# A change to a kernel

A Trainium2 kernel in raw Bass. Each change is traced through the code before it is run; then its result is given, and at the end why.

## The inputs

From the reference program:

~~~python
kernel_name = 'mk_gnn_resnorm_d4_gnn_r16_14e615'
~~~

The reference program's inputs, by name, type and shape:

~~~text
x: float32 [3125, 128]
src: int32 [53125]
dst: int32 [53125]
edge_attr_64: float32 [53125, 64]
edge_type_4: int32 [53125]
edge_weight: float32 [53125]
node_type_3: int32 [3125]
L0_gnn_W_R: float32 [4, 256, 128]
L0_gnn_b_R: float32 [4, 128]
L0_gnn_W_Q: float32 [4, 128, 128]
L0_gnn_b_Q: float32 [4, 128]
L0_gnn_W_K: float32 [4, 128, 128]
L0_gnn_b_K: float32 [4, 128]
L0_gnn_W_V: float32 [4, 128, 128]
L0_gnn_b_V: float32 [4, 128]
L0_gnn_a_w: float32 [256, 1]
L0_gnn_a_b: float32 [1]
L1_gnn_W1: float32 [320, 128]
L1_gnn_b1: float32 [128]
L1_gnn_W2: float32 [128, 128]
L1_gnn_b2: float32 [128]
L1_gnn_Wn: float32 [128, 128]
L1_gnn_bn: float32 [128]
L1_gnn_gamma: float32 [128]
L1_gnn_beta: float32 [128]
L2_gnn_global_context: float32 [64]
L2_gnn_Wk: float32 [3, 128, 128]
L2_gnn_Wq: float32 [3, 128, 128]
L2_gnn_Wv: float32 [3, 128, 128]
L2_gnn_rel_att: float32 [8, 16, 16]
L2_gnn_rel_msg: float32 [8, 16, 16]
L2_gnn_rel_pri: float32 [8]
L2_gnn_Wa: float32 [3, 128, 128]
L2_gnn_skip: float32 [3]
L2_gnn_ln_g: float32 [128]
L2_gnn_ln_b: float32 [128]
L2_gnn_film_w: float32 [64, 256]
L2_gnn_film_b: float32 [256]
~~~

## The kernel

This version passes the check below. Parts that the changes do not touch are left out, as marked.

~~~python
from contextlib import ExitStack
import concourse.bass as bass
from concourse import mybir
from concourse.alu_op_type import AluOpType as ALU
ACT = mybir.ActivationFunctionType
AX = mybir.AxisListType
F32 = mybir.dt.float32
I32 = mybir.dt.int32
P = 128
N = 3125
D = 128
E = 53125
J = 4
GE = J * P
Q = -(-E // GE)
T = Q * J
R = 4
H, DH = 8, 16
# ... lines 19 to 21 left out
K4 = 4
NGRP = -(-(N + 1 + P) // GE)
NP = NGRP * GE
WIN = 32
KEYS = WIN * R
# ... lines 27 to 29 left out
COPIES = 8
U = 4
def build(nc, x, src, dst, edge_attr_64, edge_type_4, edge_weight, node_type_3,
# ... lines 33 to 40 left out
    xs = [dram(f"x_layer{n}", [NP, D]) for n in range(4)]
    type_pad = dram("node_type_padded", [NP], I32)
    base_row = dram("tile_base", [T], I32)
    src_row = dram("src_padded", [T * P])
# ... lines 45 to 52 left out
    side = [dram(f"side_{c}", [N + P, D]) for c in range(COPIES)]
    def sb(name, shape, dt=F32):
        return top.enter_context(nc.sbuf_tensor(name, shape, dt))
    ident = sb("ident", [P, P])
# ... lines 57 to 62 left out
    src_t = sb("src_t", [P, T])
    w_t = sb("w_t", [P, T])
# ... lines 65 to 74 left out
    through = sb("through", [H, Q + 2])
# ... lines 76 to 79 left out
    def lay_out():
        with ExitStack() as ctx:
            def tmp(name, shape, dt=F32):
                return ctx.enter_context(nc.sbuf_tensor(name, shape, dt))
            def sem(name):
                return ctx.enter_context(nc.semaphore(name))
# ... lines 86 to 96 left out
            ps = [ctx.enter_context(nc.psum_tensor(f"lay_ps{i}", [P, J, Q], F32)) for i in range(5)]
            ps_row = ctx.enter_context(nc.psum_tensor("lay_row", [H, 2, P], F32))
# ... lines 99 to 203 left out
    def rows_of(table, g, width):
        flat = table.rearrange("(a k) f -> a (k f)", k=K4)
        return flat[bass.ds(g * P, P), :].rearrange("p (k f) -> p k f", f=width)
    def across(vector, n, parts=P):
        return vector.rearrange("(a n) -> a n", a=1).broadcast_to([parts, n])
    def scope(ctx, tag, slots=2):
        taken = []
        def sem(name):
            taken.append(nc.alloc_semaphore(f"{tag}_{name}"))
            return taken[-1]
# ... lines 214 to 217 left out
        return (lambda name, shape, dt=F32: ctx.enter_context(nc.sbuf_tensor(f"{tag}_{name}", shape, dt)),
                lambda name, shape: ctx.enter_context(nc.psum_tensor(f"{tag}_{name}", shape, F32)),
# ... lines 220 to 231 left out
    def pairs(eng, body):
        body(0, True)
        with eng.Fori(1, Q // 2) as i:
            body(i, False)
    def pipeline(eng, *stages):
        def turn(i, first=False, last=False):
            for u in range(U):
                for work, lag in stages:
                    if not (first and u < lag) and not (last and u >= lag):
                        work(U * i + (u - lag), lambda slots, n=u - lag: (n % slots, (U // slots) * i + n // slots))
        turn(0, first=True)
        with eng.Fori(1, Q // U) as i:
            turn(i)
        turn(Q // U, last=True)
    def hold(eng, semaphore, count):
        if not (isinstance(count, int) and count <= 0):
            eng.wait_ge(semaphore, count)
# ... lines 249 to 298 left out
                    def store(g):
                        sp.wait_ge(up_out, 4 * (g + 1))
                        sp.dma_start(rows_of(rel_table.rearrange("(n r) f -> n (r f)", r=R), g, R * D), up[:, :, :]).then_inc(up_st, 16)
                        sp.wait_ge(low_out, 4 * (g + 1))
                        sp.dma_start(rows_of(rel_window.rearrange("(n r) f -> n (r f)", r=R), g, R * D), low[:, :, :]).then_inc(low_st, 16)
# ... lines 304 to 368 left out
    def rel_scores(u_keys, e_t):
        with ExitStack() as ctx:
            tmp, psum, sem, pair = scope(ctx, "e0")
            S = 4
# ... lines 373 to 384 left out
                def load(q, at):
                    s, c = at(S)
                    for w in range(nw):
                        hold(sp, used[s], c * nw + w)
                        sp.nop(nofuse=True)
                        for j in range(J):
                            base = window_base([sp.engine], q, j)
                            sp.dma_start(window[:, s, j, :], rel_window[bass.ds(base * R + w * KEYS, KEYS), :]).then_inc(win_in[s], 16)
                def store(q, at):
                    s, c = at(S)
                    sp.wait_ge(rel_made[s], c + 1)
                    sp.dma_start(rel_edges[bass.ds(q, 1), :, :].rearrange("a p f -> (a p) f"),
                                 rel[:, s, :, :].rearrange("p j f -> p (j f)")).then_inc(rel_st[s], 16)
# ... lines 398 to 401 left out
                def turn(q, at, w=0):
                    s, c = at(2)
                    pe.wait_ge(marked[s], c * nw + w + 1)
                    hold(pe, copied[s], c * nw + w)
                    for j in range(J):
                        mm = pe.transpose(ps_t[s][:, j, :], onehot[:, s, j, :], ident[:, :])
                    mm.then_inc(turned[s], 1)
# ... lines 409 to 437 left out
                def mark(q, at):
                    s, c = at(2)
                    for w in range(nw):
                        hold(dve, turned[s], c * nw + w)
                        for j in range(J):
                            mk = dve.tensor_scalar(onehot[:, s, j, :], iota[:, w * KEYS:(w + 1) * KEYS],
                                                   key_t[:, bass.ds(q * J + j, 1)], None, ALU.is_equal)
                        mk.then_inc(marked[s], 1)
# ... lines 446 to 487 left out
        tmp, psum, sem, pair = scope(ctx, tag)
        ends, rows = tmp("ends", [Q, 2, n]), tmp("rows", [n, 2, Q + 2])
# ... lines 490 to 492 left out
        done, turned = sem("done"), sem("turned")
# ... lines 494 to 561 left out
            turned, step, exped = sem("turned"), sem("step"), sem("exped")
# ... lines 563 to 635 left out
    def rel_sums(agg, share):
        with ExitStack() as ctx:
            tmp, psum, sem, pair = scope(ctx, "g0")
            S = 4
# ... lines 640 to 647 left out
                def load(q, at):
                    s, c = at(2)
                    s4, c4 = at(S)
                    if not isinstance(q, int) or q >= S:
                        sp.wait_ge(used[s], (c - 1) * nw)
                    sp.dma_start(rel[:, s4, :, :].rearrange("p j f -> p (j f)"),
                                 rel_edges[bass.ds(q, 1), :, :].rearrange("a p f -> (a p) f")).then_inc(rel_in[s4], 16)
# ... lines 655 to 670 left out
                def mark(q, at, w=0):
                    s, c = at(2)
                    hold(dve, used[s], c * nw + w)
                    for j in range(J):
                        t = q * J + j
                        mk = dve.tensor_scalar(onehot[:, s, j, :], iota[:, w * KEYS:(w + 1) * KEYS], key_t[:, bass.ds(t, 1)],
                                               attn_t[:, bass.ds(t, 1)], ALU.is_equal, ALU.mult)
                    mk.then_inc(marked[s], 1)
# ... lines 679 to 688 left out
                def both(q, at):
                    for w in range(nw):
                        mark(q, at, w)
                        add(q, at, w)
# ... lines 693 to 741 left out
        dve.nop(nofuse=True)
# ... lines 743 to 873 left out
    def mark_nodes(dve, onehot, s, q, nw):
        for w in range(nw):
            mk = dve.tensor_tensor(onehot[:, s, w, :, :], iota[:, w * WIN:(w + 1) * WIN].unsqueeze(1).to_broadcast([P, J, WIN]),
                                   dl_t[:, bass.ds(q * J, J)].unsqueeze(2).to_broadcast([P, J, WIN]), ALU.is_equal)
        return mk
    def spread_nodes(act, spread, ps_t, s, nw):
        for w in range(nw):
            for j in range(J):
                cp = act.copy(spread[j * WIN:(j + 1) * WIN, s, w, j, :], ps_t[j * WIN:(j + 1) * WIN, w, :])
        return cp
    def load_windows(sp, window, s, table, q, nw, loaded):
        for j in range(J):
            base = window_base([sp.engine], q, j)
            for w in range(nw):
                sp.dma_start(window[j * WIN:(j + 1) * WIN, s, w, :], table[bass.ds(base + w * WIN, WIN), :]).then_inc(loaded, 16)
# ... lines 889 to 896 left out
    def messages(agg1):
        with ExitStack() as ctx:
            tmp, psum, sem, pair = scope(ctx, "e1")
            S = 4
# ... lines 901 to 914 left out
            staged, src_in, win_in, attr_in, marked, h_mm = (pair(n, S) for n in ("staged", "src_in", "win_in", "attr_in", "marked", "h_mm"))
            h_out, m_mm, biased, m_out, a_mm = (pair(n) for n in ("h_out", "m_mm", "biased", "m_out", "a_mm"))
            full = (E - (Q - 1) * GE) // P
            rest = E - (Q - 1) * GE - full * P
            LOADS = Q // S
            def sync_program(sp, nw):
# ... lines 921 to 926 left out
                def load(q, s, c, last=False):
                    hold(sp, h_mm[s], c)
                    sp.nop(nofuse=True)
                    if last:
                        rows = edge_attr_64[(Q - 1) * GE:(Q - 1) * GE + full * P, :]
# ... lines 932 to 934 left out
                    else:
                        rows = edge_attr_64[bass.ds(q * GE, GE), :]
# ... lines 937 to 945 left out
            def pe_program(pe, nw):
                pe.wait_ge(weights_in, 16 * (3 + J))
                def turn(q, at):
# ... lines 949 to 971 left out
                def send(q, at):
                    s, c = at(2)
                    pe.wait_ge(h_out[s], c + 1)
                    hold(pe, biased[s], c)
                    for j in range(J):
                        mm = pe.matmul(ps_m[s][:, j, :], hidden[:, s, j, :], w2[:, :], start=True, stop=True)
                    mm.then_inc(m_mm[s], 1)
                def collect(q, at):
                    s, c = at(2)
                    s4, c4 = at(S)
# ... lines 982 to 988 left out
            def act_program(act, nw):
                act.wait_ge(cleared, 2)
                def copy(q, at):
                    s, c = at(2)
                    if not isinstance(q, int) or q >= 2:
                        s4, c4 = at(S)
# ... lines 995 to 999 left out
                def hide(q, at):
                    s, c = at(2)
                    s4, c4 = at(S)
# ... lines 1003 to 1005 left out
                def send(q, at):
                    s, c = at(2)
                    act.wait_ge(biased[s], c + 1)
                    hold(act, a_mm[s], c)
                    act.activation(message[:, s, :, :], shifted[:, s, :, :], ACT.Relu).then_inc(m_out[s], 1)
                pipeline(act, (hide, 1), (copy, 0), (send, 2))
            def dve_program(dve, nw):
# ... lines 1013 to 1017 left out
                def mark(q, at):
                    s, c = at(S)
                    s2, c2 = at(2)
                    hold(dve, a_mm[s2], c2 - 1 if not isinstance(c2, int) or c2 > 1 else 0)
                    mark_nodes(dve, onehot, s, q, nw).then_inc(marked[s], 1)
# ... lines 1023 to 1049 left out
    def message_nodes(agg1):
        with ExitStack() as ctx:
            tmp, psum, sem, pair = scope(ctx, "n1")
            C = 3 * D
# ... lines 1054 to 1059 left out
            xg, r1, y, z, v, x2 = (tmp(n, [P, K4, D]) for n in ("xg", "r1", "y", "z", "v", "x2"))
            masked, xt = tmp("masked", [P, NT, K4, D]), tmp("xt", [P, NT, K4, D])
            rows = tmp("rows", [P, K4, C])
# ... lines 1063 to 1067 left out
            weights_in, x_in, parts, h_mm, rooted, vec, turned, xt_ready, tab_mm, rows_out, x_st, stored, ready, w_mm, w_out = (sem(n) for n in
                ("weights_in", "x_in", "parts", "h_mm", "rooted", "vec", "turned", "xt_ready", "tab_mm", "rows_out", "x_st", "stored", "ready", "w_mm", "w_out"))
            V = 17
            with nc.Block() as block:
# ... lines 1072 to 1076 left out
                def _(sp):
# ... lines 1078 to 1093 left out
                    def group(g, last):
# ... lines 1095 to 1107 left out
                def _(pe):
# ... lines 1109 to 1125 left out
                    def group(g, last):
# ... lines 1127 to 1143 left out
                def _(act):
# ... lines 1145 to 1160 left out
                    def group(g, last):
# ... lines 1162 to 1176 left out
                def _(dve):
# ... lines 1178 to 1185 left out
                    def group(g, last):
# ... lines 1187 to 1215 left out
    def head_scores(a_t):
        with ExitStack() as ctx:
            tmp, psum, sem, pair = scope(ctx, "e2")
            NWM = P // WIN
            S = 4
# ... lines 1221 to 1223 left out
            onehot = tmp("onehot", [P, 2, NWM, J, WIN])
            spread, window = tmp("spread", [P, 2, NWM, J, P]), tmp("window", [P, S, NWM, D])
            ps_t = [psum(f"ps_t{s}", [P, NWM, P]) for s in range(2)]
            ps_q = [psum(f"ps_q{s}", [P, J, D]) for s in range(2)]
            cleared = sem("cleared")
            staged, src_in, win_in, q_mm, multiplied, v_st = (pair(n, S) for n in ("staged", "src_in", "win_in", "q_mm", "multiplied", "v_st"))
            marked, turned, copied, reduced = (pair(n) for n in ("marked", "turned", "copied", "reduced"))
            def sync_program(sp, nw):
                def store(q, at):
                    s, c = at(S)
                    sp.wait_ge(src_in[s], 16 * J * (c + 1))
                    sp.dma_start(v_edges[bass.ds(q, 1), :, :].rearrange("a p (j f) -> (a p) j f", f=D), gathered[:, s, :, D:2 * D]).then_inc(v_st[s], 16)
                def load(q, at):
                    s, c = at(S)
                    hold(sp, q_mm[s], c)
                    sp.nop(nofuse=True)
                    load_windows(sp, window, s, q_window, q, nw, win_in[s])
# ... lines 1241 to 1243 left out
            def pe_program(pe, nw):
                def expand(q, at):
                    s, c = at(2)
                    s4, c4 = at(S)
                    pe.wait_ge(win_in[s4], 16 * J * nw * (c4 + 1))
                    pe.wait_ge(copied[s], c + 1)
                    before = (s4 + 2) % S
# ... lines 1251 to 1255 left out
                def turn(q, at):
                    s, c = at(2)
                    pe.wait_ge(marked[s], c + 1)
                    hold(pe, copied[s], c)
                    for w in range(nw):
                        mm = pe.transpose(ps_t[s][:, w, :], onehot[:, s, w, :, :].rearrange("p j n -> p (j n)"), ident[:, :])
                    mm.then_inc(turned[s], 1)
                pipeline(pe, (turn, 0), (expand, 1))
            def act_program(act, nw):
                act.wait_ge(cleared, 1)
                def copy(q, at):
                    s, c = at(2)
                    s4, c4 = at(S)
                    act.wait_ge(turned[s], c + 1)
                    before = (s4 + 2) % S
                    hold(act, q_mm[before], c4 + (1 if s4 >= 2 else 0))
                    spread_nodes(act, spread, ps_t[s], s, nw).then_inc(copied[s], 1)
                pipeline(act, (copy, 0))
            def dve_program(dve, nw):
                dve.memset(spread[:, :, :, :, :], 0.0).then_inc(cleared, 1)
                def mark(q, at):
                    s, c = at(2)
                    hold(dve, turned[s], c)
                    mark_nodes(dve, onehot, s, q, nw).then_inc(marked[s], 1)
                def score(q, at):
                    s, c = at(2)
                    s4, c4 = at(S)
# ... lines 1283 to 1306 left out
    def head_softmax(a_t):
        with ExitStack() as ctx:
            tmp, psum, sem, pair = scope(ctx, "s2")
# ... lines 1310 to 1312 left out
            turned, moved, step, exped, back, placed = (sem(n) for n in ("turned", "moved", "step", "exped", "back", "placed"))
# ... lines 1314 to 1316 left out
            with nc.Block() as block:
# ... lines 1318 to 1335 left out
                def _(act):
                    for h in range(H):
                        act.wait_ge(turned, h + 1)
                        act.copy(ex[:, h, :], ps_s[h % 2][:, :, :].rearrange("q j e -> q (j e)")).then_inc(moved, 1)
# ... lines 1340 to 1343 left out
                def _(dve):
# ... lines 1345 to 1352 left out
                    for h in range(H):
                        cp = dve.tensor_copy(val[:, h, :], ex[:, h, :]).then_inc(placed, 1)
                    dve.wait_ge(placed, H)
                    totals_v(dve, 1, False, heads(val), heads(scratch))
                    for h in range(H):
                        dve.reciprocal(scratch[:, h, :], val[:, h, :]).then_inc(placed, 1)
                    for h in range(H):
                        dve.wait_ge(placed, H + h + 1)
                        dve.tensor_tensor(val[:, h, :], ex[:, h, :], scratch[:, h, :], ALU.mult).then_inc(step, 1)
                    for h in range(H):
                        dve.wait_ge(back, h + 1)
                        dve.tensor_copy(scores[:, :, :, h].rearrange("p q j -> p j q"), ps_b[h % 2][:, :, :]).then_inc(placed, 1)
    def head_sums(a_t, agg2):
        with ExitStack() as ctx:
            tmp, psum, sem, pair = scope(ctx, "g2")
            NWM = P // WIN
            S = 4
            v, weighted = tmp("v", [P, S, J, D]), tmp("weighted", [P, 2, J, D])
            onehot = tmp("onehot", [P, 2, NWM, J, WIN])
            ps_a = [psum(f"ps_a{s}", [P, NWM, J, WIN]) for s in range(2)]
            cleared, added = sem("cleared"), sem("added")
            v_in, made, a_mm = pair("v_in", S), pair("made", S), pair("a_mm")
            def pe_program(pe, nw):
                def total(q, at):
                    s, c = at(2)
                    s4, c4 = at(S)
                    pe.wait_ge(made[s4], c4 + 1)
                    if not isinstance(q, int) or q >= 2:
                        pe.wait_ge(added, J * nw * (q - 1))
                    for w in range(nw):
                        for j in range(J):
                            mm = pe.matmul(ps_a[s][:, w, j, :], weighted[:, s, j, :], onehot[:, s, w, j, :], start=True, stop=True)
                    mm.then_inc(a_mm[s], 1)
                pipeline(pe, (total, 0))
            def dve_program(dve, nw):
                dve.memset(agg2[:, :], 0.0).then_inc(cleared, 1)
                dve.wait_ge(cleared, 1)
                def add(q, at):
                    s, c = at(2)
                    dve.wait_ge(a_mm[s], c + 1)
                    dve.nop(nofuse=True)
                    add_windows(dve, agg2, ps_a, s, q, nw, added)
                def weigh(q, at):
                    s, c = at(2)
                    s4, c4 = at(S)
                    hold(dve, a_mm[s], c)
                    dve.wait_ge(v_in[s4], 16 * (c4 + 1))
                    mark_nodes(dve, onehot, s, q, nw)
                    dve.tensor_tensor(weighted[:, s, :, :].rearrange("p j (h o) -> p (j h) o", o=DH),
                                      v[:, s4, :, :].rearrange("p j (h o) -> p (j h) o", o=DH),
                                      a_t[:, bass.ds(q * (J * H), J * H)].unsqueeze(2).to_broadcast([P, J * H, DH]), ALU.mult).then_inc(made[s4], 1)
                pipeline(dve, (weigh, 0), (add, 1))
            with nc.Block() as block:
                @block.sync
                def _(sp):
                    def load(q, at):
                        s, c = at(S)
                        hold(sp, made[s], c)
                        sp.dma_start(v[:, s, :, :].rearrange("p j f -> p (j f)"),
                                     v_edges[bass.ds(q, 1), :, :].rearrange("a p f -> (a p) f")).then_inc(v_in[s], 16)
                    pipeline(sp, (load, 0))
# ... lines 1414 to 1419 left out
    def head_nodes(agg2):
        with ExitStack() as ctx:
            tmp, psum, sem, pair = scope(ctx, "n2")
# ... lines 1423 to 1426 left out
            types, mask = tmp("types", [P, NGRP, K4], I32), tmp("mask", [P, NT, NGRP * K4])
            keep = tmp("keep", [P, NGRP * K4])
            part = tmp("part", [P, GE])
            xg, y, z, v, x3 = (tmp(n, [P, K4, D]) for n in ("xg", "y", "z", "v", "x3"))
# ... lines 1431 to 1434 left out
            weights_in, x_in, parts, h_mm, rooted, vec, pre, stored, film_mm, sig = (sem(n) for n in
                ("weights_in", "x_in", "parts", "h_mm", "rooted", "vec", "pre", "stored", "film_mm", "sig"))
            V = 20
            n_pre = 1 + NT + NT + 2 + NT
            with nc.Block() as block:
                @block.sync
                def _(sp):
# ... lines 1442 to 1447 left out
                    def group(g, last):
                        if not last:
                            sp.wait_ge(vec, V * g + 15)
                            sp.dma_start(xg[:, :, :], rows_of(xs[2], g + 1, D)).then_inc(x_in, 16)
                        sp.wait_ge(vec, V * g + V)
                        sp.dma_start(rows_of(xs[3], g, D), x3[:, :, :]).then_inc(stored, 16)
                    sp.dma_start(xg[:, :, :], rows_of(xs[2], 0, D)).then_inc(x_in, 16)
                    over_groups(sp, group)
                    sp.wait_ge(stored, 16 * NGRP)
                @block.tensor
                def _(pe):
# ... lines 1459 to 1461 left out
                    def hidden(g):
                        pe.wait_ge(parts, g + 1)
# ... lines 1464 to 1466 left out
                    def group(g, last):
                        if not last:
                            pe.wait_ge(vec, V * g + 4)
                            hidden(g + 1)
                    hidden(0)
                    over_groups(pe, group)
                @block.scalar
                def _(act):
                    act.wait_ge(weights_in, 16 * 8)
                    act.activation(alpha[:, :], skip[:, :], ACT.Sigmoid).then_inc(sig, 1)
                    def cut(g):
                        hold(act, h_mm, g)
                        act.copy(part[:, :], agg2[:, bass.ds(g * GE, GE)]).then_inc(parts, 1)
                    def group(g, last):
                        if not last:
                            cut(g + 1)
                        act.wait_ge(vec, V * g + 7)
                        act.activation(root[:, :], var_eps[:, :], ACT.Sqrt).then_inc(rooted, 1)
                        act.wait_ge(vec, V * g + 18)
                        act.activation(root[:, :], var_eps[:, :], ACT.Sqrt).then_inc(rooted, 1)
                    cut(0)
                    over_groups(act, group)
                @block.vector
                def _(dve):
                    dve.wait_ge(weights_in, 16 * 8)
                    dve.tensor_copy(context_all[:, :], context[:, 0:1].to_broadcast([CTX, P])).then_inc(pre, 1)
                    for t in range(NT):
                        dve.tensor_scalar(mask[:, t, :], types[:, :, :].rearrange("p g k -> p (g k)"), float(t), None, ALU.is_equal).then_inc(pre, 1)
# ... lines 1495 to 1505 left out
                    wide_b = lambda a: a.unsqueeze(1).to_broadcast([P, K4, D])
                    def group(g, last):
                        at = V * g
                        dve.wait_ge(h_mm, g + 1)
                        dve.wait_ge(x_in, 16 * (g + 1))
                        for k in range(K4):
                            st = dve.tensor_scalar(y[:, k, :], xg[:, k, :], keep[:, bass.ds(g * K4 + k, 1)], None, ALU.mult)
                        st.then_inc(vec, 1)
                        for t in range(NT):
                            dve.wait_ge(vec, at + 1 + t)
                            to, frm = ((z, y), (y, z), (z, y))[t]
                            for k in range(K4):
                                st = dve.scalar_tensor_tensor(out=to[:, k, :], in0=ps_h[k][:, t * D:(t + 1) * D], scalar=mask[:, t, bass.ds(g * K4 + k, 1)],
# ... lines 1519 to 1522 left out
                        dve.wait_ge(rooted, 2 * g + 1)
# ... lines 1524 to 1530 left out
                        dve.tensor_tensor(v[:, :, :], y[:, :, :], xg[:, :, :], ALU.add).then_inc(vec, 1)
# ... lines 1532 to 1535 left out
                        at = at + 5
                        dve.wait_ge(vec, at)
                        dve.tensor_tensor(z[:, :, :], v[:, :, :], xg[:, :, :], ALU.add).then_inc(vec, 1)
                        dve.wait_ge(vec, at + 1)
                        norm_stats(dve, z, stats, mean_var, var_eps, vec, at + 1)
                        dve.wait_ge(rooted, 2 * g + 2)
                        hold(dve, stored, 16 * g)
                        norm_apply(dve, x3, z, mean_var, root, inverse, vec, at + 4)
                    over_groups(dve, group)
    def propagate():
# ... lines 1546 to 1619 stand in the diff
                dve.wait_ge(cleared, 3)
                dve.tensor_tensor_reduce(junk[:, 0, :], ident[:, :], iota[:, 0:P], 1.0, 0.0, ALU.mult, ALU.add, spare[:, :]).then_inc(cleared, 1)
                dve.wait_ge(cleared, 4)
                dve.tensor_scalar(below[:, :], iota[:, 0:P], spare[:, 0:1], None, ALU.is_lt).then_inc(cleared, 1)
# ... lines 1624 to 1677 stand in the diff
                def _(sp):
                    both_ways(sp, lambda nw: sync_program(sp, nw))
                @block.tensor
                def _(pe):
                    both_ways(pe, lambda nw: pe_program(pe, nw))
                @block.scalar
                def _(act):
                    both_ways(act, lambda nw: act_program(act, nw))
                @block.vector
                def _(dve):
                    both_ways(dve, lambda nw: dve_program(dve, nw))
# ... lines 1689 to 1732 stand in the diff
                    with act.Fori(0, whole + 1) as g:
                        act.wait_ge(vec, V * g + V - 2)
# ... lines 1735 to 1760 stand in the diff
    with ExitStack() as layer0:
        agg = layer0.enter_context(nc.sbuf_tensor("agg0", [P, NP * R], F32))
        share = layer0.enter_context(nc.sbuf_tensor("share", [1, NP * R], F32))
        with ExitStack() as edges0:
            u_keys = edges0.enter_context(nc.sbuf_tensor("u_keys", [P, D], F32))
            e_bias = edges0.enter_context(nc.sbuf_tensor("e_bias", [Q, R], F32))
            e_t = edges0.enter_context(nc.sbuf_tensor("e_t", [P, T], F32))
            rel_tables(u_keys, e_bias, agg, share)
            rel_scores(u_keys, e_t)
# ... lines 1770 to 1777 left out
    if stop == 5:
        dump(nc, dbg, dict(x1=xs[1], msg_table=msg_table, msg_window=msg_window))
# ... lines 1780 to 1788 left out
    if stop == 7:
        dump(nc, dbg, dict(x2=xs[2], kv=kv_table, qw=q_window))
# ... lines 1791 to 1804 left out
    if stop == 10:
        dump(nc, dbg, dict(x3=xs[3]))
# ... lines 1807 to 1810 left out
def dump(nc, dbg, what):
    with nc.semaphore("dumped") as s, nc.Block() as block:
        @block.sync
        def _(sp):
            for n, (k, a) in enumerate(what.items()):
                if k in dbg:
                    sp.dma_start(dbg[k], a[tuple(slice(None) for _ in a.shape)] if not isinstance(a, bass.AP) else a).then_inc(s, 16)
            sp.wait_ge(s, 16 * len([k for k in what if k in dbg]))
OUT = ((N, D), "float32")
# ... lines 1820 to 1833 left out
~~~

## The check

Each version is built for the chip and then run in the instruction-level simulator with its race detector on. The run must end, and the outputs must be finite and agree with the reference within bounds. A version can fail by a data race, a semaphore race, a deadlock, NaN or inf, wrong values, a read of memory that it has not written, or a refusal by the build. The simulator fills memory that was never written with NaN and refuses most reads of bytes that still belong to an earlier tile.

## Change 1, to the kernel above

~~~diff
--- before.py
+++ after.py
@@ -1546,74 +1546,78 @@
         with ExitStack() as ctx:
             tmp, psum, sem, pair = scope(ctx, "e3")
             NWM = P // WIN
-            src_all = tmp("src_all", [P, 2, J, P])
+            S = 4
+            src_all = tmp("src_all", [P, S, J, P])
             equal = tmp("equal", [P, 2, J, P])
             junk, below, spare = tmp("junk", [P, J, P]), tmp("below", [P, P]), tmp("spare", [P, 1])
             earlier, again, shift = tmp("earlier", [P, 2, J]), tmp("again", [P, 2, J]), tmp("shift", [P, 2, J])
-            row = tmp("row", [P, 2, J], I32)
-            weighted, merged = tmp("weighted", [P, 2, J, D]), tmp("merged", [P, 2, J, D])
+            row = tmp("row", [P, S, J], I32)
+            weighted, merged = tmp("weighted", [P, 2, J, D]), tmp("merged", [P, S, J, D])
             onehot = tmp("onehot", [P, 2, NWM, J, WIN])
-            spread, window = tmp("spread", [P, 2, NWM, J, P]), tmp("window", [P, 2, NWM, D])
+            spread, window = tmp("spread", [P, 2, NWM, J, P]), tmp("window", [P, S, NWM, D])
             ps_t = [psum(f"ps_t{s}", [P, NWM, P]) for s in range(2)]
             ps_y = [psum(f"ps_y{s}", [P, J, D]) for s in range(2)]
             ps_z = [psum(f"ps_z{s}", [P, J, D]) for s in range(2)]
             cleared = sem("cleared")
-            src_in, win_in, marked, turned, copied, y_mm, y_out, compared, z_mm, z_out, placed, counted = (pair(n) for n in
-                ("src_in", "win_in", "marked", "turned", "copied", "y_mm", "y_out", "compared", "z_mm", "z_out", "placed", "counted"))
+            src_in, win_in, y_mm, counted = (pair(n, S) for n in ("src_in", "win_in", "y_mm", "counted"))
+            marked, turned, copied, y_out, compared, z_mm, z_out, placed = (pair(n) for n in
+                ("marked", "turned", "copied", "y_out", "compared", "z_mm", "z_out", "placed"))
             sent = [sem(f"sent{c}") for c in range(COPIES)]
             def sync_program(sp, nw):
-                with sp.Fori(0, Q // 2) as i:
-                    for s in range(2):
-                        sp.wait_ge(counted[s], i)
-                        sp.dma_start(src_all[:, s, :, :].rearrange("p j e -> p (j e)"),
-                                     src_row.rearrange("(q e) -> q e", e=GE)[bass.ds(2 * i + s, 1), :].broadcast_to([P, GE])).then_inc(src_in[s], 16)
-                        sp.wait_ge(y_mm[s], i)
-                        sp.nop(nofuse=True)
-                        load_windows(sp, window, s, xs[3], 2 * i + s, nw, win_in[s])
+                def load(q, at):
+                    s, c = at(S)
+                    hold(sp, counted[s], c)
+                    sp.dma_start(src_all[:, s, :, :].rearrange("p j e -> p (j e)"),
+                                 src_row.rearrange("(q e) -> q e", e=GE)[bass.ds(q, 1), :].broadcast_to([P, GE])).then_inc(src_in[s], 16)
+                    hold(sp, y_mm[s], c)
+                    sp.nop(nofuse=True)
+                    load_windows(sp, window, s, xs[3], q, nw, win_in[s])
+                pipeline(sp, (load, 0))
             def pe_program(pe, nw):
-                def expand(i, s):
-                    pe.wait_ge(win_in[s], 16 * J * nw * (i + 1))
-                    pe.wait_ge(copied[s], i + 1)
-                    pe.wait_ge(y_out[s], i)
+                def expand(q, at):
+                    s, c = at(2)
+                    s4, c4 = at(S)
+                    pe.wait_ge(win_in[s4], 16 * J * nw * (c4 + 1))
+                    pe.wait_ge(copied[s], c + 1)
+                    hold(pe, y_out[s], c)
                     for j in range(J):
                         for w in range(nw):
-                            mm = pe.matmul(ps_y[s][:, j, :], spread[:, s, w, j, :], window[:, s, w, :], start=(w == 0), stop=(w == nw - 1))
-                    mm.then_inc(y_mm[s], 1)
-                def merge(i, s):
-                    pe.wait_ge(compared[s], i + 1)
-                    pe.wait_ge(y_out[s], i + 1)
-                    pe.wait_ge(z_out[s], i)
+                            mm = pe.matmul(ps_y[s][:, j, :], spread[:, s, w, j, :], window[:, s4, w, :], start=(w == 0), stop=(w == nw - 1))
+                    mm.then_inc(y_mm[s4], 1)
+                def merge(q, at):
+                    s, c = at(2)
+                    pe.wait_ge(compared[s], c + 1)
+                    pe.wait_ge(y_out[s], c + 1)
+                    hold(pe, z_out[s], c)
                     for j in range(J):
                         mm = pe.matmul(ps_z[s][:, j, :], equal[:, s, j, :], weighted[:, s, j, :], start=True, stop=True)
                     mm.then_inc(z_mm[s], 1)
-                def body(i, first):
-                    for s in range(2):
-                        pe.wait_ge(marked[s], i + 1)
-                        pe.wait_ge(copied[s], i)
-                        for w in range(nw):
-                            mm = pe.transpose(ps_t[s][:, w, :], onehot[:, s, w, :, :].rearrange("p j n -> p (j n)"), ident[:, :])
-                        mm.then_inc(turned[s], 1)
-                        if not (first and s == 0):
-                            merge(i - 1 + s, 1 - s)
-                        expand(i, s)
-                pairs(pe, body)
-                merge(Q // 2 - 1, 1)
+                def turn(q, at):
+                    s, c = at(2)
+                    pe.wait_ge(marked[s], c + 1)
+                    hold(pe, copied[s], c)
+                    for w in range(nw):
+                        mm = pe.transpose(ps_t[s][:, w, :], onehot[:, s, w, :, :].rearrange("p j n -> p (j n)"), ident[:, :])
+                    mm.then_inc(turned[s], 1)
+                pipeline(pe, (turn, 0), (expand, 1), (merge, 2))
             def act_program(act, nw):
                 act.wait_ge(cleared, 3)
-                def body(i, first):
-                    for s in range(2):
-                        act.wait_ge(turned[s], i + 1)
-                        act.wait_ge(y_mm[s], i)
-                        spread_nodes(act, spread, ps_t[s], s, nw).then_inc(copied[s], 1)
-                        if not (first and s == 0):
-                            merged_out(i - 1 + s, 1 - s, s)
-                def merged_out(i, s, turn):
-                    act.wait_ge(z_mm[s], i + 1)
-                    for j in range(J):
-                        act.wait_ge(sent[s * J + j], 16 * i)
-                    act.copy(merged[:, s, :, :], ps_z[s][:, :, :]).then_inc(z_out[s], 1)
-                pairs(act, body)
-                merged_out(Q // 2 - 1, 1, 0)
+                def copy(q, at):
+                    s, c = at(2)
+                    s4, c4 = at(S)
+                    act.wait_ge(turned[s], c + 1)
+                    before = (s4 + 2) % S
+                    hold(act, y_mm[before], c4 + (1 if s4 >= 2 else 0))
+                    spread_nodes(act, spread, ps_t[s], s, nw).then_inc(copied[s], 1)
+                def move(q, at):
+                    s, c = at(2)
+                    s4, c4 = at(S)
+                    act.wait_ge(z_mm[s], c + 1)
+                    if not isinstance(q, int) or q >= S:
+                        for j in range(J):
+                            act.wait_ge(sent[s * J + j], 16 * (c - 1))
+                    act.copy(merged[:, s4, :, :], ps_z[s][:, :, :]).then_inc(z_out[s], 1)
+                pipeline(act, (copy, 0), (move, 2))
             def dve_program(dve, nw):
                 dve.memset(spread[:, :, :, :, :], 0.0).then_inc(cleared, 1)
                 dve.tensor_scalar(spare[:, :], ident[:, 0:1], 0.0, None, ALU.mult).then_inc(cleared, 1)
@@ -1624,54 +1628,57 @@
                 dve.wait_ge(cleared, 5)
                 dve.tensor_scalar(spare[:, :], spare[:, :], float(N), None, ALU.add).then_inc(cleared, 1)
                 dve.wait_ge(cleared, 6)
-                def weigh(i, s):
-                    dve.wait_ge(y_mm[s], i + 1)
-                    dve.wait_ge(z_mm[s], i)
+                def mark(q, at):
+                    s, c = at(2)
+                    hold(dve, turned[s], c)
+                    mark_nodes(dve, onehot, s, q, nw).then_inc(marked[s], 1)
+                def weigh(q, at):
+                    s, c = at(2)
+                    s4, c4 = at(S)
+                    dve.wait_ge(y_mm[s4], c4 + 1)
+                    hold(dve, z_mm[s], c)
                     dve.tensor_tensor(weighted[:, s, :, :], ps_y[s][:, :, :],
-                                      w_t[:, bass.ds((2 * i + s) * J, J)].unsqueeze(2).to_broadcast([P, J, D]), ALU.mult).then_inc(y_out[s], 1)
-                def compare(i, s):
-                    q = 2 * i + s
-                    dve.wait_ge(src_in[s], 16 * (i + 1))
-                    dve.wait_ge(z_mm[s], i)
+                                      w_t[:, bass.ds(q * J, J)].unsqueeze(2).to_broadcast([P, J, D]), ALU.mult).then_inc(y_out[s], 1)
+                def compare(q, at):
+                    s, c = at(2)
+                    s4, c4 = at(S)
+                    dve.wait_ge(src_in[s4], 16 * (c4 + 1))
+                    hold(dve, z_mm[s], c)
                     for j in range(J):
-                        eq = dve.tensor_scalar(equal[:, s, j, :], src_all[:, s, j, :], src_t[:, bass.ds(q * J + j, 1)], None, ALU.is_equal)
+                        eq = dve.tensor_scalar(equal[:, s, j, :], src_all[:, s4, j, :], src_t[:, bass.ds(q * J + j, 1)], None, ALU.is_equal)
                     eq.then_inc(compared[s], 1)
-                    dve.wait_ge(compared[s], i + 1)
+                    dve.wait_ge(compared[s], c + 1)
+                    hold(dve, counted[(s4 + 3) % S], c4 + (1 if s4 >= 1 else 0))
                     for j in range(J):
                         cnt = dve.tensor_tensor_reduce(junk[:, j, :], equal[:, s, j, :], below[:, :], 1.0, 0.0, ALU.mult, ALU.add, earlier[:, s, j:j + 1])
-                    cnt.then_inc(counted[s], 1)
-                    dve.wait_ge(counted[s], i + 1)
+                    cnt.then_inc(counted[s4], 1)
+                    dve.wait_ge(counted[s4], c4 + 1)
                     dve.tensor_scalar(again[:, s, :], earlier[:, s, :], 0.0, None, ALU.is_gt)
                     dve.tensor_scalar(shift[:, s, :], src_t[:, bass.ds(q * J, J)], spare[:, 0:1], -1.0, ALU.subtract, ALU.mult).then_inc(placed[s], 1)
-                    dve.wait_ge(placed[s], 3 * i + 1)
+                    dve.wait_ge(placed[s], 3 * c + 1)
                     dve.tensor_tensor(shift[:, s, :], shift[:, s, :], again[:, s, :], ALU.mult).then_inc(placed[s], 1)
-                    dve.wait_ge(placed[s], 3 * i + 2)
-                    for j in range(J):
-                        dve.wait_ge(sent[s * J + j], 16 * i)
-                    dve.tensor_tensor(row[:, s, :], shift[:, s, :], src_t[:, bass.ds(q * J, J)], ALU.add).then_inc(placed[s], 1)
-                def body(i, first):
-                    for s in range(2):
-                        dve.wait_ge(turned[s], i)
-                        mark_nodes(dve, onehot, s, 2 * i + s, nw).then_inc(marked[s], 1)
-                        if s == 1 or not first:
-                            dve.wait_ge(counted[1 - s], i + s)
-                        compare(i, s)
-                        weigh(i, s)
-                pairs(dve, body)
+                    dve.wait_ge(placed[s], 3 * c + 2)
+                    if not isinstance(q, int) or q >= S:
+                        for j in range(J):
+                            dve.wait_ge(sent[s * J + j], 16 * (c - 1))
+                    dve.tensor_tensor(row[:, s4, :], shift[:, s, :], src_t[:, bass.ds(q * J, J)], ALU.add).then_inc(placed[s], 1)
+                pipeline(dve, (mark, 0), (compare, 1), (weigh, 1))
             with nc.Block() as block:
                 @block.gpsimd
                 def _(pool):
                     pool.memset(junk[:, 1, 0:1], 0.0).then_inc(cleared, 1)
-                    with pool.Fori(0, Q // 2) as i:
-                        for s in range(2):
-                            pool.wait_ge(z_out[s], i + 1)
-                            pool.wait_ge(placed[s], 3 * (i + 1))
-                            for j in range(J):
-                                c = s * J + j
-                                pool.wait_ge(sent[c], 16 * i)
-                                pool.nop(nofuse=True)
-                                pool.indirect_dma_start(side[c], bass.IndirectOffsetOnAxis(ap=row[:, s, j:j + 1], axis=0),
-                                                        merged[:, s, j, :], None, compute_op=ALU.add).then_inc(sent[c], 16)
+                    def send(q, at):
+                        s, c = at(2)
+                        s4, c4 = at(S)
+                        pool.wait_ge(z_out[s], c + 1)
+                        pool.wait_ge(placed[s], 3 * (c + 1))
+                        for j in range(J):
+                            copy = s * J + j
+                            hold(pool, sent[copy], 16 * c)
+                            pool.nop(nofuse=True)
+                            pool.indirect_dma_start(side[copy], bass.IndirectOffsetOnAxis(ap=row[:, s4, j:j + 1], axis=0),
+                                                    merged[:, s4, j, :], None, compute_op=ALU.add).then_inc(sent[copy], 16)
+                    pipeline(pool, (send, 0))
                     for c in range(COPIES):
                         pool.wait_ge(sent[c], 16 * (Q // 2))
                 @block.sync
@@ -1689,44 +1696,55 @@
     def last_nodes():
         with ExitStack() as ctx:
             tmp, psum, sem, pair = scope(ctx, "n3")
-            xg, total, y, z = (tmp(n, [P, K4, D]) for n in ("xg", "total", "y", "z"))
-            parts = tmp("parts", [P, COPIES, K4, D])
+            xg = tmp("xg", [P, 2, K4, D])
+            total, y, z = (tmp(n, [P, K4, D]) for n in ("total", "y", "z"))
+            parts = tmp("parts", [P, 2, COPIES, K4, D])
             stats, mean_var = tmp("stats", [P, K4, 6]), tmp("mean_var", [P, K4, 2])
             var_eps, root, inverse = (tmp(n, [P, K4]) for n in ("var_eps", "root", "inverse"))
-            x_in, rooted, vec, stored = sem("x_in"), sem("rooted"), sem("vec"), sem("stored")
+            x_in = pair("x_in")
+            rooted, vec, stored = sem("rooted"), sem("vec"), sem("stored")
             V = COPIES + 7
             whole = N // GE
             rest = N - whole * GE
+            def two_by_two(eng, group):
+                for s in range(2):
+                    group(0, s)
+                with eng.Fori(1, whole // 2) as i:
+                    for s in range(2):
+                        group(i, s)
             with nc.Block() as block:
                 @block.sync
                 def _(sp):
-                    def body(g, rows):
-                        parts_n = rows // K4
-                        sp.wait_ge(vec, V * g)
-                        if rows == GE:
-                            sp.dma_start(xg[:, :, :], rows_of(xs[3], g, D)).then_inc(x_in, 16)
-                            for c in range(COPIES):
-                                flat = side[c][0:whole * GE, :].rearrange("(a k) f -> a (k f)", k=K4)
-                                sp.dma_start(parts[:, c, :, :].rearrange("p k f -> p (k f)"), flat[bass.ds(g * P, P), :]).then_inc(x_in, 16)
-                        else:
-                            sp.dma_start(xg[:, :, :], rows_of(xs[3], g, D)).then_inc(x_in, 16)
-                            for c in range(COPIES):
-                                flat = side[c][whole * GE:whole * GE + parts_n * K4, :].rearrange("(a k) f -> a (k f)", k=K4)
-                                sp.dma_start(parts[0:parts_n, c, :, :].rearrange("p k f -> p (k f)"), flat).then_inc(x_in, 16)
+                    def load(i, s):
+                        g = 2 * i + s
+                        hold(sp, vec, V * (g - 1) if not isinstance(i, int) or i > 0 else 0)
+                        sp.dma_start(xg[:, s, :, :], rows_of(xs[3], g, D)).then_inc(x_in[s], 16)
+                        for c in range(COPIES):
+                            flat = side[c][0:whole * GE, :].rearrange("(a k) f -> a (k f)", k=K4)
+                            sp.dma_start(parts[:, s, c, :, :].rearrange("p k f -> p (k f)"), flat[bass.ds(g * P, P), :]).then_inc(x_in[s], 16)
+                    def store(g):
                         sp.wait_ge(vec, V * (g + 1))
-                        if rows == GE:
-                            flat = out[0:whole * GE, :].rearrange("(a k) f -> a (k f)", k=K4)
-                            sp.dma_start(flat[bass.ds(g * P, P), :], z[:, :, :].rearrange("p k f -> p (k f)")).then_inc(stored, 16)
-                        else:
-                            n = rest // K4
-                            sp.dma_start(out[whole * GE:whole * GE + n * K4, :].rearrange("(a k) f -> a (k f)", k=K4),
-                                         z[0:n, :, :].rearrange("p k f -> p (k f)")).then_inc(stored, 16)
-                            left = rest - n * K4
-                            sp.dma_start(out[N - left:N, :].rearrange("(a k) f -> a (k f)", k=left),
-                                         z[n:n + 1, 0:left, :].rearrange("p k f -> p (k f)")).then_inc(stored, 16)
-                    with sp.Fori(0, whole) as g:
-                        body(g, GE)
-                    body(whole, -(-rest // K4) * K4)
+                        flat = out[0:whole * GE, :].rearrange("(a k) f -> a (k f)", k=K4)
+                        sp.dma_start(flat[bass.ds(g * P, P), :], z[:, :, :].rearrange("p k f -> p (k f)")).then_inc(stored, 16)
+                    def both(i, s):
+                        load(i, s)
+                        if not isinstance(i, int) or i > 0 or s > 0:
+                            store(2 * i + s - 1)
+                    two_by_two(sp, both)
+                    sp.wait_ge(vec, V * (whole - 1))
+                    parts_n = -(-rest // K4)
+                    sp.dma_start(xg[:, 0, :, :], rows_of(xs[3], whole, D)).then_inc(x_in[0], 16)
+                    for c in range(COPIES):
+                        flat = side[c][whole * GE:whole * GE + parts_n * K4, :].rearrange("(a k) f -> a (k f)", k=K4)
+                        sp.dma_start(parts[0:parts_n, 0, c, :, :].rearrange("p k f -> p (k f)"), flat).then_inc(x_in[0], 16)
+                    store(whole - 1)
+                    sp.wait_ge(vec, V * (whole + 1))
+                    n = rest // K4
+                    sp.dma_start(out[whole * GE:whole * GE + n * K4, :].rearrange("(a k) f -> a (k f)", k=K4),
+                                 z[0:n, :, :].rearrange("p k f -> p (k f)")).then_inc(stored, 16)
+                    left = rest - n * K4
+                    sp.dma_start(out[N - left:N, :].rearrange("(a k) f -> a (k f)", k=left),
+                                 z[n:n + 1, 0:left, :].rearrange("p k f -> p (k f)")).then_inc(stored, 16)
                     sp.wait_ge(stored, 16 * (whole + 2))
                 @block.scalar
                 def _(act):
@@ -1735,26 +1753,30 @@
                         act.activation(root[:, :], var_eps[:, :], ACT.Sqrt).then_inc(rooted, 1)
                 @block.vector
                 def _(dve):
-                    with dve.Fori(0, whole + 1) as g:
+                    def group(i, s):
+                        g = 2 * i + s
                         at = V * g
-                        dve.wait_ge(x_in, 16 * (COPIES + 1) * (g + 1))
-                        dve.tensor_tensor(total[:, :, :], parts[:, 0, :, :], parts[:, 1, :, :], ALU.add).then_inc(vec, 1)
+                        dve.wait_ge(x_in[s], 16 * (COPIES + 1) * (i + 1))
+                        hold(dve, vec, at)
+                        dve.tensor_tensor(total[:, :, :], parts[:, s, 0, :, :], parts[:, s, 1, :, :], ALU.add).then_inc(vec, 1)
                         for c in range(2, COPIES):
                             dve.wait_ge(vec, at + c - 1)
-                            dve.tensor_tensor(total[:, :, :], total[:, :, :], parts[:, c, :, :], ALU.add).then_inc(vec, 1)
+                            dve.tensor_tensor(total[:, :, :], total[:, :, :], parts[:, s, c, :, :], ALU.add).then_inc(vec, 1)
                         at = at + COPIES - 1
                         dve.wait_ge(vec, at)
-                        dve.scalar_tensor_tensor(out=y[:, :, :], in0=total[:, :, :], scalar=3.0, in1=xg[:, :, :],
+                        dve.scalar_tensor_tensor(out=y[:, :, :], in0=total[:, :, :], scalar=3.0, in1=xg[:, s, :, :],
                                                  op0=ALU.mult, op1=ALU.add).then_inc(vec, 1)
                         dve.wait_ge(vec, at + 1)
                         dve.tensor_scalar(y[:, :, :], y[:, :, :], 0.25, None, ALU.mult).then_inc(vec, 1)
                         dve.wait_ge(vec, at + 2)
-                        dve.tensor_tensor(total[:, :, :], y[:, :, :], xg[:, :, :], ALU.add).then_inc(vec, 1)
+                        dve.tensor_tensor(total[:, :, :], y[:, :, :], xg[:, s, :, :], ALU.add).then_inc(vec, 1)
                         dve.wait_ge(vec, at + 3)
                         norm_stats(dve, total, stats, mean_var, var_eps, vec, at + 3)
                         dve.wait_ge(rooted, g + 1)
-                        dve.wait_ge(stored, 16 * g)
+                        hold(dve, stored, 16 * g)
                         norm_apply(dve, z, total, mean_var, root, inverse, vec, at + 6)
+                    two_by_two(dve, group)
+                    group(whole // 2, 0)
     lay_out()
     if stop == 1:
         dump(nc, dbg, dict(key_t=key_t, dl_t=dl_t, rel_idx=rel_idx, src_t=src_t, w_t=w_t, same=same, pen=pen, cont=cont, through=through, wide=wide, base_sb=base_sb))
~~~

### Trace

1. The diff, in order.
 - propagate buffers: `src_all`, `row`, `merged` and `window` go from 2 to S = 4 slots.
 - propagate semaphores: `src_in`, `win_in`, `y_mm`, `counted` become four each; the other eight names stay two each.
 - SP, PE, ACT, DVE and Pool programs move from `Fori`/`pairs` to `pipeline` with lags.
 - DVE: `mark`, `compare`, `weigh` are split; `row` is indexed by s4, and the `sent` wait is relaxed to 16*(c-1).
 - ACT: `merged` is indexed by s4, with the same relaxation.
 - last_nodes: `xg` and `parts` get 2 slots and `x_in` becomes a pair; groups run two by two; SP prefetches and stores one group late; a wait on `vec` is added in DVE.

2. Trip counts. E = 53125 and GE = 512 give Q = 104, so Q//U = 26. `turn(0, first=True)` drops work with u < lag, the loop covers i = 1..25, and `turn(26, last=True)` keeps only u < lag. With lag 2, q runs 0,1 in trip 0, 2..5 at i = 1, and 102,103 in the last. Every stage covers 0..103 once. For n = -2, `at(4)` gives slot 2, c4 = i-1, and `at(2)` gives slot 0, c = 2i-1; at i = 1, q = 2, that is c4 = 0, c = 1. Correct.

3. SP loads. `hold(sp, counted[s], c)`: q = 4 has c = 1 and needs count 1 on slot 0, which q = 0 gives by `cnt.then_inc(counted[s4], 1)`. The comparisons reading `src_all` finished earlier, because DVE waited on `compared` before counting. `hold(sp, y_mm[s], c)` makes expand(q-4) finish before `window` is refilled. The expand wait is the full 16*J*nw*(c4+1), and the refill follows that expand, so no two loads of one slot share the count in flight. Closed.

4. PE and ACT around `spread`. Can copy(q) overwrite a spread slot still in use? The slot's last reader is expand(q-2). At q = 2, s4 = 2, before = 0, the wait is y_mm[0] >= 1, which is expand(0). At q = 4, s4 = 0, before = 2, c4 = 1: y_mm[2] >= 1 is expand(2). At q = 103, s4 = 3, c4 = 25: y_mm[1] >= 26 is expand(101). Holds everywhere.

5. PSUM. `ps_t`, `ps_y` and `ps_z` are each 4*128*4 = 2048 bytes, one bank, six in all. turn(q) holds `copied[s]` >= c, expand(q) holds `y_out[s]` >= c, merge(q) holds `z_out[s]` >= c: each is the evacuation of q-2. Readers wait on `turned`, `y_mm[s4]` >= c4+1 and `z_mm` >= c+1. In `expand` each j group finishes its w loop before the next begins, so a `start` clearing the bank's bits does not break an open group. Sound.

6. DVE buffers. `equal` and `weighted` are last read by merge(q-2), covered by `hold(dve, z_mm[s], c)` in both functions. `junk` is shared by consecutive batches: the wait on `counted[(s4 + 3) % S]` at q = 4 is counted[3] >= 1 (q = 3), and at q = 1 counted[0] >= 1 (q = 0). At q = 3 in the loop, c4 = 0 and the wait is counted[2] >= 1. `earlier` is read after `counted[s4]` >= c4+1. `again` has no increment, but the Trainium skill's VectorE queue is FIFO and the following `shift` increments `placed`; this consumer relation is unchanged, with the waits 3c+1 and 3c+2. The last row write brings 3c+3, which Pool demands. Closed.

7. Is `sent` >= 16*(c-1) enough for `row[:, s4]` and `merged[:, s4]`? The slot was last read by send(q-4), which has index c-2 on `sent[s*J+j]`, so its completion is 16*(c-1). Could partial increments of send(q-2) supply it? Pool holds `sent[copy]` >= 16*c before send(q), so send(q-2) starts only after q-4 completed in full; the Trainium skill's warning on two DMAs sharing a count does not apply. At q = 2,3 in the loop c = 1, so the wait is 0, and nothing used those slots. Final count is 52 sends per copy, matching `16 * (Q // 2)`. Accumulates into one `side[copy]` remain serialized by the same hold, and the four j go to different copies.

8. Deadlock in propagate. At step q, DVE does mark(q), compare(q-1), weigh(q-1); PE does turn(q), expand(q-1), merge(q-2); ACT does copy(q), move(q-2). weigh(q-1) waits for expand(q-1), which follows turn(q), which needs mark(q), already issued. expand(q-1) needs copy(q-1), an earlier ACT step. merge(q-2) needs compare and weigh of q-2, DVE step q-1. compare(q-1) needs merge(q-3), PE step q-1, and send(q-5), whose move is ACT step q-3. move(q-2) needs send(q-6). All edges point backward, and in the drain (merge 102, 103) likewise. SP's load(q) needs only batch q-4. No cycle.

9. last_nodes counts. whole = 6, rest = 53, V = 15. `two_by_two` covers g = 0..5, then `group(3, 0)` does g = 6. SP: load(g) holds vec >= 15*(g-1), which is group g-2 finished; g = 2 waits 15. The tail waits 75, groups 0..4, then refills slot 0. Each load is 9 DMAs, 144 per trip, and the DVE waits 144*(i+1); the last is 576 after loads 0, 2, 4, 6. `parts_n` = 14, so rows 3072..3127 lie inside side's 3253; partitions 14..127 hold group 4's bytes, written.

10. The late store. norm_apply for g holds `stored` >= 16*g, so store(g-1) has read `z`. SP issues load(g), then store(g-1), which needs only group g-1; DVE group g waits for that, so no cycle. Tail: store(5), wait 105, two more stores: 8 DMAs = 16*(whole+2). `total` of group g is guarded by `hold(dve, vec, at)`. ACT's wait 15g+13 equals the position after norm_stats (7+3+3), and DVE waits `rooted` >= g+1 before reusing var_eps. The bodies of norm_stats and norm_apply are left out, but their base offsets at+3 and at+6 and V are unchanged.

11. Space. propagate gains 4+4+4 KiB plus a little `row`, about 54.5 KiB of large buffers, and last_nodes gains 18 KiB to about 42. The surrounding total cannot be formed; head_scores prints similarly sized spread and window buffers. Semaphores in propagate number 16+16+1+8 = 41.

12. Nothing followed to a failure. The riskiest new access is the rewriting of `row`/`merged` slots while an indirect DMA is outstanding, closed by `act.wait_ge(sent[s * J + j], 16 * (c - 1))` and its DVE twin together with Pool's `hold(pool, sent[copy], 16 * c)`. The forecast is a pass.

Verdict before the run: it passes the check (chance of passing: 88 in 100).

### Result

The version passed the check.

## Why change 1 passed

A near version failed with a data race:

~~~text
RaceCondition: Single-core race (core 0)
WRITE(n3_total) without proper synchronization with prior op READ(n3_total) which is DVE instruction #7047, but this WRITE is only synchronized with DVE instructions through #7046.
Prior Instruction I-26572 : DVE TensorScalarPtr wait:S[n3_vec]>=14 out=[dt.float32@n3_z_set:[[512, 128], [1, 128]]] in=[dt.float32@n3_total_set:[[512, 128], [1, 128]], dt.float32@n3_mean_var_set:[[8, 128], [1, 1]], dt.float32@n3_inverse_set:[[4, 128], [1, 1]]] op0=AluOpType.subtract reverse0=False op1=AluOpType.mult reverse1=False apply_transpose=False is_tensor_scalar_addr=False is_scalar_tensor_tensor=False is_tensor_tensor_scan=False negate_second_output=False 
[cut]
~~~

From that version to this one:

~~~diff
--- before.py
+++ after.py
@@ -1758,4 +1758,5 @@
                         at = V * g
                         dve.wait_ge(x_in[s], 16 * (COPIES + 1) * (i + 1))
+                        hold(dve, vec, at)
                         dve.tensor_tensor(total[:, :, :], parts[:, s, 0, :, :], parts[:, s, 1, :, :], ALU.add).then_inc(vec, 1)
                         for c in range(2, COPIES):
~~~

In `last_nodes` the weak place is `total`. Group g's first add overwrites it, while `norm_apply` of group g-1 still reads it to write `z`. Before the change SP issued the loads after `sp.wait_ge(vec, V * g)`, so the DVE's `x_in` wait also implied that group g-1 had finished. Now SP prefetches after `V * (g - 1)`, and with no wait at all for g = 0 and 1. `x_in[s]` therefore says nothing about group g-1, and the `stored` wait comes only after `total` has been rewritten. The added `hold(dve, vec, at)` restores the order. For g = 1 it waits for 15, the whole of V = 15.

The near version lacks just that line. Its message names a `n3_total` read in an instruction that waits `n3_vec` >= 14 and writes `n3_z`. That is group 0's `norm_apply`, whose base is 7 + 6 = 13. A later write of `n3_total` is ordered only through DVE #7046, not through the read #7047. The writer is cut off; likely it is group 1's first add. The deciding rule comes from the message: the checker wants proper synchronization (here a wait or an explicit drain) even between two DVE instructions, a read and a later write of the same buffer.

In propagate, `sent` >= 16*(c-1) together with Pool's `hold(pool, sent[copy], 16 * c)` protects the reused slots.

On a chip. No chip run of this version is shown, and a pass in the simulator leaves that open.

The trace in hindsight. The forecast was right. Step 10 decided it: "`total` of group g is guarded by `hold(dve, vec, at)`" is the line the near version lacks, though the step did not say that the removed SP wait used to give this order. One detail is false. Step 7 says "At q = 2,3 in the loop c = 1, so the wait is 0", of `row` and `merged` alike; `compare` has lag 1, so its q = 2 falls in trip 0, where `q >= S` skips the wait. Only `move` has both in the loop. The conclusion stands. Step 10 rested on the left-out bodies of `norm_stats` and `norm_apply`, step 11 on a total it could not form; the pass settles both for this build and simulator.

To carry over. When a load is prefetched a group earlier by relaxing its wait, check which single-slot buffers (here `total`) were ordered only through that load's semaphore, and look for a new wait before their first rewrite.
